# A change to a kernel

A Trainium2 kernel in Tile for eight cores. Each change is traced through the code before it is run; then its result is given, and at the end why.

## The inputs

From the reference program:

~~~python
kernel_name = 'mk_xattn_ffn_d1_seqx_r8_bc0f2d'
~~~

The reference program's inputs, by name, type and shape, before any split over the cores:

~~~text
x: bfloat16 [16, 128, 256]
ctx_2048: bfloat16 [16, 128, 256]
L0_xattn_time_decay: bfloat16 [256]
L0_xattn_time_first: bfloat16 [256]
L0_ffn_gate_w: bfloat16 [704, 256]
L0_ffn_up_w: bfloat16 [704, 256]
L0_ffn_down_w: bfloat16 [256, 704]
L0_ffn_gate_s: bfloat16 [704]
L0_ffn_up_s: bfloat16 [704]
L0_ffn_down_s: bfloat16 [256]
~~~

## The kernel

This version passes the check below.

~~~python
import concourse.bass as bass
import concourse.tile as tile
from concourse import mybir
from concourse.libnrt import (
    PhysicalAddress,
    get_dma_mask_from_physical,
    logical_to_physical_core_id,
)
BF = mybir.dt.bfloat16
F32 = mybir.dt.float32
ACTF = mybir.ActivationFunctionType
ALU = mybir.AluOpType
ET = mybir.EngineType
EPS = 1e-5
NS = 88
CN = [120, 120, 116, 116, 116, 116]
CO = [0, 120, 240, 356, 472, 588]
GROUPS = [[1, 2, 3], [4, 5, 6, 7]]
def input_shard_spec():
    s = ("core_a", "core_b", "hbm")
    return {
        "x": (s, None, None),
        "ctx_2048": (s, None, None),
        "L0_ffn_gate_w": (s, None),
        "L0_ffn_up_w": (s, None),
        "L0_ffn_down_w": (s, None),
        "L0_ffn_gate_s": (s,),
        "L0_ffn_up_s": (s,),
        "L0_ffn_down_s": (s,),
    }
def kernel(tc, ins, outs):
    nc = tc.nc
    x, ctx = ins["x"], ins["ctx_2048"]
    td, tf = ins["L0_xattn_time_decay"], ins["L0_xattn_time_first"]
    gw, uw, dw = ins["L0_ffn_gate_w"], ins["L0_ffn_up_w"], ins["L0_ffn_down_w"]
    gs, us, ds = ins["L0_ffn_gate_s"], ins["L0_ffn_up_s"], ins["L0_ffn_down_s"]
    out = outs[0]
    ve, sc, gp, pe, sy = nc.vector, nc.scalar, nc.gpsimd, nc.tensor, nc.sync
    B2 = range(2)
    with (
        tc.sbuf_pool(name="sb", bufs=1) as sb,
        tc.psum_pool(name="ps", bufs=1) as ps,
        tc.manual_schedule(engines={ET.PE, ET.DVE, ET.Activation, ET.SP, ET.Pool}),
    ):
        def T(shape, dt, name):
            return sb.tile(shape, dt, name=name)
        xt = [T([128, 256], BF, f"xt{b}") for b in B2]
        ct = T([128, 2, 256], BF, "ct")
        gun = T([NS, 2, 256], BF, "gun")
        dn = T([32, 708], BF, "dn")
        tdc, tdr, tfr = T([128, 2], BF, "tdc"), T([1, 256], BF, "tdr"), T([1, 256], BF, "tfr")
        gst, ust, dst_ = T([NS, 1], BF, "gst"), T([NS, 1], BF, "ust"), T([32, 1], BF, "dst")
        mineG, mineD = T([128, 4, NS], BF, "mineG"), T([120, 6 * 32], BF, "mineD")
        allG, allD = T([128, 4, 8, NS], BF, "allG"), T([120, 8, 6 * 32], BF, "allD")
        every = [T([128, 7, 256], BF, f"every{b}") for b in B2]
        mine = [T([128, 256], BF, f"mine{b}") for b in B2]
        I2, negI = T([128, 2, 128], BF, "I2"), T([128, 128], BF, "negI")
        I = I2[:, 0, :]
        I1 = I2[:, 1, :]
        sc.preload_act_table_set("natural_log_exp_and_others")
        sy.dma_start(out=xt[0][:], in_=x[0])
        sc.dma_start(out=tdr[:], in_=td[:].rearrange("(a c) -> a c", a=1))
        sy.dma_start(out=xt[1][:], in_=x[1])
        sc.dma_start(out=tdc[:], in_=td[:].rearrange("(a p) -> p a", p=128))
        sy.dma_start(out=ct[:], in_=ctx[:, :, :].rearrange("b p c -> p b c"))
        sy.dma_start(out=tfr[:], in_=tf[:].rearrange("(a c) -> a c", a=1))
        sy.dma_start(out=gun[:, 0, :], in_=gw[:, :])
        sy.dma_start(out=gun[:, 1, :], in_=uw[:, :])
        sy.dma_start(out=dn[:, 0:704], in_=dw[:, :])
        Z = T([128, 512], BF, "Z")
        ve.memset(Z[:], 0.0)
        ve.memset(I2[:], 0.0)
        ve.memset(negI[:], 0.0)
        gp.affine_select(out=I2[:], in_=I2[:], compare_op=ALU.not_equal, fill=1.0, base=0,
                         pattern=[[0, 2], [-1, 128]], channel_multiplier=1)
        gp.affine_select(out=negI[:], in_=negI[:], compare_op=ALU.not_equal, fill=-1.0, base=0,
                         pattern=[[-1, 128]], channel_multiplier=1)
        gp.dma_start(out=gst[:], in_=gs[:].rearrange("(p a) -> p a", a=1))
        gp.dma_start(out=ust[:], in_=us[:].rearrange("(p a) -> p a", a=1))
        gp.dma_start(out=dst_[:], in_=ds[:].rearrange("(p a) -> p a", a=1))
        epst = T([128, 1], F32, "epst")
        nhalf = T([128, 1], F32, "nhalf")
        ve.memset(epst[:], EPS)
        ve.memset(nhalf[:], -0.5)
        one, none = T([1, 128], BF, "one"), T([1, 128], BF, "none")
        ve.memset(one[:], 1.0)
        ve.memset(none[:], -1.0)
        At = [T([128, 2, 129], BF, f"At{b}") for b in B2]
        Bt = [T([128, 2, 129], BF, f"Bt{b}") for b in B2]
        Gv = [T([128, 2, 129], BF, f"Gv{b}") for b in B2]
        FG = [T([128, 2, 2, 129], F32, f"FG{b}") for b in B2]
        Pt = [T([128, 2, 129], BF, f"Pt{b}") for b in B2]
        Et = [T([128, 2, 128], BF, f"Et{b}") for b in B2]
        for b in B2:
            ve.memset(FG[b][:, :, :, 0:1], 0.0)
            ve.memset(Gv[b][:, :, 0:1], 0.0)
            ve.memset(Pt[b][:, :, 0:1], 0.0)
            ve.memset(Et[b][:, :, 0:1], 1.0)
        ve.memset(dn[:, 704:708], 0.0)
        wdec = T([128, 2], F32, "wdec")
        er, eh, el = T([1, 256], F32, "er"), T([1, 256], BF, "eh"), T([1, 256], BF, "el")
        with tc.collective(replica_groups=[list(range(8))],
                           shared_outs=[allG[:], allD[:], every[0][:], every[1][:]],
                           sems=3 + len(GROUPS)) as cc:
            stt = {}
            def stats(src, nm):
                st, mv = T([128, 6], F32, f"st{nm}"), T([128, 2], F32, f"mv{nm}")
                ve.bn_stats(out=st[:], in_=src)
                ve.bn_aggr(out=mv[:], in_=st[:])
                stt[nm] = mv
            def rstd_act(nm):
                rs, mv = T([128, 1], F32, f"rs{nm}"), stt[nm]
                sc.activation(rs[:], mv[:, 1:2], ACTF.Ln, bias=epst[:, 0:1])
                sc.activation(rs[:], rs[:], ACTF.Exp, scale=-0.5)
                stt[nm + "r"] = rs
            def rstd_pool(nm):
                rs, mv = T([128, 1], F32, f"rs{nm}"), stt[nm]
                ve.tensor_scalar(out=rs[:], in0=mv[:, 1:2], scalar1=EPS, scalar2=None, op0=ALU.add)
                gp.tensor_tensor(out=rs[:], in0=rs[:], in1=nhalf[:], op=ALU.pow)
                stt[nm + "r"] = rs
            def norm(src, dst, nm):
                ve.tensor_scalar(out=dst, in0=src, scalar1=stt[nm][:, 0:1], scalar2=stt[nm + "r"][:, 0:1],
                                 op0=ALU.subtract, op1=ALU.mult)
            def mm(o, l, r, start=False):
                pe.matmul(o, lhsT=l, rhs=r, start=start, stop=True, skip_group_check=True)
            kt = [T([128, 256], BF, f"kt{b}") for b in B2]
            vT = T([128, 2, 2, 128], BF, "vT")
            def bank(name, tag, shape=(128, 2, 2, 128), dt=F32):
                return ps.tile(list(shape), dt, name=name, tag=tag, bufs=1)
            names = []
            def busy(n, name="p5", w=256):
                t = bank(f"busy{len(names)}", name, (128, 512))
                names.append(t)
                for _ in range(n):
                    mm(t[:, 0:w], Z[:, 0:128], Z[:, 0:w], start=True)
            busy(7, "p3", 512)
            X0 = [bank("X00", "p0", (128, 2, 128)), bank("X01", "p1", (128, 2, 128))]
            X1 = bank("X1", "p3")
            XF = [X0, [X1[:, 0], X1[:, 1]]]
            XE = [bank("XE0", "p2"), bank("XE1", "p4")]
            def kT(b):
                for c in B2:
                    mm(XF[b][c][:, 1, :], kt[b][:, c * 128:(c + 1) * 128], I, start=(b == 0 or c == 0))
                for c in B2:
                    mm(XE[b][:, 0, c, :], kt[b][:, c * 128:(c + 1) * 128], I, start=(c == 0))
            def wF(b, c):
                s = slice(c * 128, (c + 1) * 128)
                mm(XF[b][c][:, 0, :], eh[:, s], none[:])
                mm(XF[b][c][:, 0, :], el[:, s], none[:])
            def uE(b):
                for c in B2:
                    mm(XE[b][:, 0, c, :], tfr[:, c * 128:(c + 1) * 128], one[:])
            def vTr():
                vps = bank("vps", "p5", (128, 2, 2, 128), BF)
                for b in B2:
                    for c in B2:
                        pe.transpose(vps[:, b, c, :], ct[:, b, c * 128:(c + 1) * 128], I)
                return vps
            def scanP(b, c):
                ve.tensor_tensor_scan(Pt[b][:, c, 1:129], wdec[:, c:c + 1].to_broadcast([128, 128]),
                                      XF[b][c][:, 1, :], -1e38, ALU.add, ALU.max)
            def diffs(b, c):
                mm(XF[b][c][:, 0, :], I, Pt[b][:, c, 0:128])
                mm(XF[b][c][:, :, :], negI[:], Pt[b][:, c:c + 1, 1:129].to_broadcast([128, 2, 128]))
            def diffE(b):
                mm(XE[b][:, 0], negI[:], Pt[b][:, :, 0:128])
            Ev = [T([128, 2, 128], BF, f"Ev{b}") for b in B2]
            N = [T([128, 2, 128], BF, f"N{b}") for b in B2]
            LD = [T([128, 2, 128], F32, f"LD{b}") for b in B2]
            R = [T([128, 2, 128], BF, f"R{b}") for b in B2]
            yT = [T([128, 2, 128], BF, f"yT{b}") for b in B2]
            def expFG(b, c):
                sc.activation(FG[b][:, :, c, 1:129], XF[b][c][:, :, :], ACTF.Exp)
            def expE(b):
                sc.activation(Et[b][:, :, 1:128], XE[b][:, 0, :, 1:128], ACTF.Exp)
            def gv(b, c):
                gp.tensor_mul(out=Gv[b][:, c, 1:129], in0=FG[b][:, 1, c, 1:129], in1=vT[:, b, c, :])
            def ev(b):
                gp.tensor_mul(out=Ev[b][:], in0=Et[b][:], in1=vT[:, b])
            def flat(ap):
                return ap.rearrange("p c t -> p (c t)")
            def scan(dst, d1, b):
                ve.tensor_tensor_scan(flat(dst[b][:]), flat(FG[b][:, 0]), flat(d1), 0.0, ALU.mult, ALU.add)
            def scanc(dst, d1, b, c):
                ve.tensor_tensor_scan(dst[b][:, c], FG[b][:, 0, c], d1[:, c], 0.0, ALU.mult, ALU.add)
            def emin(b):
                ve.tensor_scalar(out=Et[b][:], in0=Et[b][:], scalar1=float(2.0 ** 60), scalar2=None, op0=ALU.min)
            def den(b):
                mm(XE[b][:, 1], I, Et[b][:])
                mm(XE[b][:, 1], I, Bt[b][:, :, 0:128])
            def recip(b):
                sc.activation(LD[b][:], XE[b][:, 1], ACTF.Ln)
                sc.activation(R[b][:], LD[b][:], ACTF.Exp, scale=-1.0)
            def num(b):
                ve.tensor_tensor(out=N[b][:], in0=At[b][:, :, 0:128], in1=Ev[b][:], op=ALU.add)
            def yy(b):
                ve.tensor_tensor(out=yT[b][:], in0=N[b][:], in1=R[b][:], op=ALU.mult)
            gps, dps = bank("gps", "p6", (128, 4, NS)), bank("dps", "p7", (128, 6, 32))
            ht = [T([128, 256], BF, f"ht{b}") for b in B2]
            hT = T([128, 2, 2, 128], BF, "hT")
            hd = T([128, 6, 2, 128], BF, "hd")
            acc = []
            def resid(b):
                acc.append(bank(f"acc{b}", f"p{6 + b}", (128, 256)))
                mm(acc[b][:], I, xt[b][:], start=True)
            def addy(b):
                for c in B2:
                    mm(acc[b][:, c * 128:(c + 1) * 128], yT[b][:, c, :], I)
            def hTr(b):
                hp = bank(f"hp{b}", "p5", (128, 2, 128), BF)
                for c in B2:
                    pe.transpose(hp[:, c, :], ht[b][:, c * 128:(c + 1) * 128], I)
                return hp
            gflat = allG[:].rearrange("p g r k -> p g (r k)")
            gut = {}
            def gate_up(b, p):
                n = CN[2 * p]
                gu = bank(f"gu{b}{p}", f"p{(3 * b + p) % 5}")
                gut[b, p] = gu
                first = True
                for q in B2:
                    for jj in B2:
                        o = CO[2 * p + jj]
                        for c in B2:
                            mm(gu[0:n, q, jj, :], gflat[:, 2 * q + c, o:o + n], hT[:, b, c, :], start=first)
                            first = False
            def silu(b, p):
                n = CN[2 * p]
                sg = sb.tile([128, 2, 128], BF, name="sg", bufs=3)
                sc.activation(sg[0:n], gut[b, p][0:n, 0], ACTF.Silu)
                ve.tensor_tensor(out=hd[0:n, 2 * p:2 * p + 2, b, :], in0=gut[b, p][0:n, 1], in1=sg[0:n], op=ALU.mult)
            def down(b, p):
                for jj in B2:
                    j = 2 * p + jj
                    n = CN[j]
                    mm(acc[b][:], hd[0:n, j, b, :], allD[0:n, :, j * 32:j * 32 + 32])
            stats(xt[0][:], "a0")
            sc.activation(er[:], tdr[:], ACTF.Exp)
            rstd_act("a0")
            sc.activation(eh[:], tdr[:], ACTF.Exp)
            sc.activation(wdec[:], tdc[:], ACTF.Exp)
            gp.tensor_scalar(out=wdec[:], in0=wdec[:], scalar1=-1.0, scalar2=None, op0=ALU.mult)
            gp.tensor_sub(out=el[:], in0=er[:], in1=eh[:])
            norm(xt[0][:], kt[0][:], "a0")
            stats(xt[1][:], "a1")
            rstd_act("a1")
            kT(0)
            uE(0)
            vps = vTr()
            sc.copy(out=vT[:, 0], in_=vps[:, 0])
            sc.copy(out=vT[:, 1], in_=vps[:, 1])
            scanP(0, 0)
            scanP(0, 1)
            norm(xt[1][:], kt[1][:], "a1")
            for c in B2:
                wF(0, c)
                diffs(0, c)
            diffE(0)
            dg = T([NS, 2, NS], BF, "dg")
            dd = T([32, 32], BF, "dd")
            for q, s in enumerate((gst, ust)):
                gp.tensor_mul(out=dg[:, q, :], in0=I[0:NS, 0:NS], in1=s[:].to_broadcast([NS, NS]))
            gp.tensor_mul(out=dd[:], in0=I[0:32, 0:32], in1=dst_[:].to_broadcast([32, 32]))
            kT(1)
            uE(1)
            expFG(0, 0)
            expFG(0, 1)
            expE(0)
            gv(0, 0)
            gv(0, 1)
            for q in B2:
                for c in B2:
                    mm(gps[:, 2 * q + c, :], gun[:, q, c * 128:(c + 1) * 128], dg[:, q, :], start=(q + c == 0))
            for j in range(6):
                mm(dps[0:120, j, :], dn[:, CO[j]:CO[j] + 120], dd[:], start=(j == 0))
            sc.copy(out=mineG[:], in_=gps[:])
            gi = cc.remote_dma_broadcast_einops(allG[:], mineG[:], remote_sem=cc.sems[0], repeat="R p g k -> S p g R k")
            scanc(Bt, FG[0][:, 1], 0, 0)
            scanP(1, 0)
            scanc(Bt, FG[0][:, 1], 0, 1)
            scanP(1, 1)
            emin(0)
            ev(0)
            busy(4)
            for c in B2:
                wF(1, c)
            for c in B2:
                diffs(1, c)
            diffE(1)
            den(0)
            sc.copy(out=mineD[:], in_=dps[0:120].rearrange("p j d -> p (j d)"))
            expFG(1, 0)
            expFG(1, 1)
            expE(1)
            recip(0)
            gv(1, 0)
            gv(1, 1)
            di = cc.remote_dma_broadcast_einops(allD[:], mineD[:], remote_sem=cc.sems[1], repeat="R p f -> S p R f")
            resid(0)
            resid(1)
            busy(4)
            scan(At, Gv[0][:], 0)
            num(0)
            emin(1)
            ev(1)
            scan(Bt, FG[1][:, 1], 1)
            den(1)
            busy(2)
            yy(0)
            addy(0)
            busy(8)
            recip(1)
            scan(At, Gv[1][:], 1)
            stats(acc[0][:], "b0")
            rstd_act("b0")
            sc.preload_act_table_set("silu_and_others")
            num(1)
            yy(1)
            addy(1)
            busy(3)
            norm(acc[0][:], ht[0][:], "b0")
            hp = hTr(0)
            stats(acc[1][:], "b1")
            rstd_pool("b1")
            ve.tensor_copy(out=hT[:, 0], in_=hp[:])
            busy(5, "p4")
            cc.wait_inc(cc.sems[0], gi, acquire=[allG[:]])
            cc.wait_inc(cc.sems[1], di, acquire=[allD[:]])
            gate_up(0, 0)
            norm(acc[1][:], ht[1][:], "b1")
            silu(0, 0)
            gate_up(0, 1)
            hp = hTr(1)
            ve.tensor_copy(out=hT[:, 1], in_=hp[:])
            gate_up(0, 2)
            silu(0, 1)
            gate_up(1, 0)
            silu(0, 2)
            down(0, 0)
            down(0, 1)
            gate_up(1, 1)
            silu(1, 0)
            down(0, 2)
            gate_up(1, 2)
            silu(1, 1)
            sc.copy(out=mine[0][:], in_=acc[0][:])
            down(1, 0)
            silu(1, 2)
            down(1, 1)
            down(1, 2)
            ve.tensor_copy(out=mine[1][:], in_=acc[1][:])
            ov = out[:, :, :].rearrange("(r b) p c -> b p r c", b=2)
            for arm in tc.SwitchCoreId([ET.Pool, ET.SP], n=256):
                r = arm.logical % 8
                tgt = logical_to_physical_core_id(arm.logical - r, arm.node_id_4, trn_type="TRN2")
                pa = PhysicalAddress.from_phys(tgt, node_id=arm.node_id_4)
                if r == 0:
                    sy.dma_start(out=ov[0][:, 0:1, :], in_=mine[0][:].rearrange("p (a c) -> p a c", a=1))
                    cc.wait_inc(cc.sems[2], 8 * 7, acquire=[every[0][:]])
                    sy.dma_start(out=ov[0][:, 1:8, :], in_=every[0][:])
                    sy.dma_start(out=ov[1][:, 0:1, :], in_=mine[1][:].rearrange("p (a c) -> p a c", a=1))
                    for i, g in enumerate(GROUPS):
                        s, e = g[0] - 1, g[-1]
                        cc.wait_inc(cc.sems[3 + i], 8 * len(g), acquire=[every[1][:, s:e]])
                        sy.dma_start(out=ov[1][:, s + 1:e + 1, :], in_=every[1][:, s:e, :])
                    continue
                avail = get_dma_mask_from_physical(arm.pa.phys, tgt)
                engs = [e for e in range(16) if avail >> e & 1]
                mask = sum(1 << e for e in engs[:8])
                for b in B2:
                    sem = cc.sems[2] if b == 0 else cc.sems[3 + [r in g for g in GROUPS].index(True)]
                    cc.remote_dma(every[b][:, r - 1, :], mine[b][:], remote_sem=sem,
                                  pid=pa.pnc, routing_id=pa.rid, dma_engine_mask=mask)
~~~

## The check

Each version is built for the chip and then run in the instruction-level simulator with its race detector on. The run must end, and the outputs must be finite and agree with the reference within bounds. A version can fail by a data race, a semaphore race, a deadlock, NaN or inf, wrong values, a read of memory that it has not written, or a refusal by the build. The simulator fills memory that was never written with NaN and refuses most reads of bytes that still belong to an earlier tile. Tile gives a tile its slot at its first write; tiles of one tag take their slots in the order in which the code first writes them, while other ready work may be reordered; a deadlock over slots is found when the kernel is built.

## Change 1, to the kernel above

~~~diff
--- before.py
+++ after.py
@@ -15,7 +15,6 @@
 NS = 88
 CN = [120, 120, 116, 116, 116, 116]
 CO = [0, 120, 240, 356, 472, 588]
-GROUPS = [[1, 2, 3], [4, 5, 6, 7]]
 def input_shard_spec():
     s = ("core_a", "core_b", "hbm")
     return {
@@ -52,28 +51,26 @@
         gst, ust, dst_ = T([NS, 1], BF, "gst"), T([NS, 1], BF, "ust"), T([32, 1], BF, "dst")
         mineG, mineD = T([128, 4, NS], BF, "mineG"), T([120, 6 * 32], BF, "mineD")
         allG, allD = T([128, 4, 8, NS], BF, "allG"), T([120, 8, 6 * 32], BF, "allD")
-        every = [T([128, 7, 256], BF, f"every{b}") for b in B2]
+        every = [T([128, 8, 256], BF, f"every{b}") for b in B2]
         mine = [T([128, 256], BF, f"mine{b}") for b in B2]
-        I2, negI = T([128, 2, 128], BF, "I2"), T([128, 128], BF, "negI")
-        I = I2[:, 0, :]
-        I1 = I2[:, 1, :]
+        I, negI = T([128, 128], BF, "I")[:], T([128, 128], BF, "negI")[:]
         sc.preload_act_table_set("natural_log_exp_and_others")
         sy.dma_start(out=xt[0][:], in_=x[0])
         sc.dma_start(out=tdr[:], in_=td[:].rearrange("(a c) -> a c", a=1))
         sy.dma_start(out=xt[1][:], in_=x[1])
         sc.dma_start(out=tdc[:], in_=td[:].rearrange("(a p) -> p a", p=128))
+        sy.dma_start(out=tfr[:], in_=tf[:].rearrange("(a c) -> a c", a=1))
         sy.dma_start(out=ct[:], in_=ctx[:, :, :].rearrange("b p c -> p b c"))
-        sy.dma_start(out=tfr[:], in_=tf[:].rearrange("(a c) -> a c", a=1))
         sy.dma_start(out=gun[:, 0, :], in_=gw[:, :])
         sy.dma_start(out=gun[:, 1, :], in_=uw[:, :])
         sy.dma_start(out=dn[:, 0:704], in_=dw[:, :])
         Z = T([128, 512], BF, "Z")
         ve.memset(Z[:], 0.0)
-        ve.memset(I2[:], 0.0)
-        ve.memset(negI[:], 0.0)
-        gp.affine_select(out=I2[:], in_=I2[:], compare_op=ALU.not_equal, fill=1.0, base=0,
-                         pattern=[[0, 2], [-1, 128]], channel_multiplier=1)
-        gp.affine_select(out=negI[:], in_=negI[:], compare_op=ALU.not_equal, fill=-1.0, base=0,
+        ve.memset(I, 0.0)
+        ve.memset(negI, 0.0)
+        gp.affine_select(out=I, in_=I, compare_op=ALU.not_equal, fill=1.0, base=0,
+                         pattern=[[-1, 128]], channel_multiplier=1)
+        gp.affine_select(out=negI, in_=negI, compare_op=ALU.not_equal, fill=-1.0, base=0,
                          pattern=[[-1, 128]], channel_multiplier=1)
         gp.dma_start(out=gst[:], in_=gs[:].rearrange("(p a) -> p a", a=1))
         gp.dma_start(out=ust[:], in_=us[:].rearrange("(p a) -> p a", a=1))
@@ -101,7 +98,7 @@
         er, eh, el = T([1, 256], F32, "er"), T([1, 256], BF, "eh"), T([1, 256], BF, "el")
         with tc.collective(replica_groups=[list(range(8))],
                            shared_outs=[allG[:], allD[:], every[0][:], every[1][:]],
-                           sems=3 + len(GROUPS)) as cc:
+                           sems=5) as cc:
             stt = {}
             def stats(src, nm):
                 st, mv = T([128, 6], F32, f"st{nm}"), T([128, 2], F32, f"mv{nm}")
@@ -134,45 +131,43 @@
                 for _ in range(n):
                     mm(t[:, 0:w], Z[:, 0:128], Z[:, 0:w], start=True)
             busy(7, "p3", 512)
-            X0 = [bank("X00", "p0", (128, 2, 128)), bank("X01", "p1", (128, 2, 128))]
-            X1 = bank("X1", "p3")
-            XF = [X0, [X1[:, 0], X1[:, 1]]]
+            XF = [[bank(f"X{b}{c}", t, (128, 2, 128)) for c, t in enumerate(ts)]
+                  for b, ts in enumerate((("p0", "p1"), ("p3", "p6")))]
             XE = [bank("XE0", "p2"), bank("XE1", "p4")]
-            def kT(b):
-                for c in B2:
-                    mm(XF[b][c][:, 1, :], kt[b][:, c * 128:(c + 1) * 128], I, start=(b == 0 or c == 0))
-                for c in B2:
-                    mm(XE[b][:, 0, c, :], kt[b][:, c * 128:(c + 1) * 128], I, start=(c == 0))
-            def wF(b, c):
-                s = slice(c * 128, (c + 1) * 128)
-                mm(XF[b][c][:, 0, :], eh[:, s], none[:])
-                mm(XF[b][c][:, 0, :], el[:, s], none[:])
-            def uE(b):
-                for c in B2:
-                    mm(XE[b][:, 0, c, :], tfr[:, c * 128:(c + 1) * 128], one[:])
-            def vTr():
-                vps = bank("vps", "p5", (128, 2, 2, 128), BF)
-                for b in B2:
-                    for c in B2:
-                        pe.transpose(vps[:, b, c, :], ct[:, b, c * 128:(c + 1) * 128], I)
+            gps, dps = bank("gps", "p0", (128, 4, NS)), bank("dps", "p1", (128, 6, 32))
+            def kTw(b):
+                for c in B2:
+                    s = slice(c * 128, (c + 1) * 128)
+                    mm(XF[b][c][:, 1, :], kt[b][:, s], negI, start=True)
+                    mm(XF[b][c][:, 0, :], eh[:, s], one[:])
+                    mm(XF[b][c][:, 0, :], el[:, s], one[:])
+            def kTu(b):
+                for c in B2:
+                    s = slice(c * 128, (c + 1) * 128)
+                    mm(XE[b][:, 0, c, :], kt[b][:, s], negI, start=(c == 0))
+                    mm(XE[b][:, 0, c, :], tfr[:, s], none[:])
+            def vTr(b):
+                vps = bank(f"vps{b}", "p5", (128, 2, 128), BF)
+                for c in B2:
+                    pe.transpose(vps[:, c, :], ct[:, b, c * 128:(c + 1) * 128], I)
                 return vps
             def scanP(b, c):
                 ve.tensor_tensor_scan(Pt[b][:, c, 1:129], wdec[:, c:c + 1].to_broadcast([128, 128]),
-                                      XF[b][c][:, 1, :], -1e38, ALU.add, ALU.max)
+                                      XF[b][c][:, 1, :], 1e38, ALU.add, ALU.min)
             def diffs(b, c):
                 mm(XF[b][c][:, 0, :], I, Pt[b][:, c, 0:128])
-                mm(XF[b][c][:, :, :], negI[:], Pt[b][:, c:c + 1, 1:129].to_broadcast([128, 2, 128]))
+                mm(XF[b][c][:, :, :], negI, Pt[b][:, c:c + 1, 1:129].to_broadcast([128, 2, 128]))
             def diffE(b):
-                mm(XE[b][:, 0], negI[:], Pt[b][:, :, 0:128])
+                mm(XE[b][:, 0], negI, Pt[b][:, :, 0:128])
             Ev = [T([128, 2, 128], BF, f"Ev{b}") for b in B2]
             N = [T([128, 2, 128], BF, f"N{b}") for b in B2]
             LD = [T([128, 2, 128], F32, f"LD{b}") for b in B2]
             R = [T([128, 2, 128], BF, f"R{b}") for b in B2]
             yT = [T([128, 2, 128], BF, f"yT{b}") for b in B2]
             def expFG(b, c):
-                sc.activation(FG[b][:, :, c, 1:129], XF[b][c][:, :, :], ACTF.Exp)
+                sc.activation(FG[b][:, :, c, 1:129], XF[b][c][:, :, :], ACTF.Exp, scale=-1.0)
             def expE(b):
-                sc.activation(Et[b][:, :, 1:128], XE[b][:, 0, :, 1:128], ACTF.Exp)
+                sc.activation(Et[b][:, :, 1:128], XE[b][:, 0, :, 1:128], ACTF.Exp, scale=-1.0)
             def gv(b, c):
                 gp.tensor_mul(out=Gv[b][:, c, 1:129], in0=FG[b][:, 1, c, 1:129], in1=vT[:, b, c, :])
             def ev(b):
@@ -195,7 +190,6 @@
                 ve.tensor_tensor(out=N[b][:], in0=At[b][:, :, 0:128], in1=Ev[b][:], op=ALU.add)
             def yy(b):
                 ve.tensor_tensor(out=yT[b][:], in0=N[b][:], in1=R[b][:], op=ALU.mult)
-            gps, dps = bank("gps", "p6", (128, 4, NS)), bank("dps", "p7", (128, 6, 32))
             ht = [T([128, 256], BF, f"ht{b}") for b in B2]
             hT = T([128, 2, 2, 128], BF, "hT")
             hd = T([128, 6, 2, 128], BF, "hd")
@@ -207,7 +201,7 @@
                 for c in B2:
                     mm(acc[b][:, c * 128:(c + 1) * 128], yT[b][:, c, :], I)
             def hTr(b):
-                hp = bank(f"hp{b}", "p5", (128, 2, 128), BF)
+                hp = bank(f"hp{b}", "p5" if b else "p3", (128, 2, 128), BF)
                 for c in B2:
                     pe.transpose(hp[:, c, :], ht[b][:, c * 128:(c + 1) * 128], I)
                 return hp
@@ -215,7 +209,7 @@
             gut = {}
             def gate_up(b, p):
                 n = CN[2 * p]
-                gu = bank(f"gu{b}{p}", f"p{(3 * b + p) % 5}")
+                gu = bank(f"gu{b}{p}", f"p{(0, 1, 2, 4, 3, 0)[3 * b + p]}")
                 gut[b, p] = gu
                 first = True
                 for q in B2:
@@ -234,40 +228,38 @@
                     j = 2 * p + jj
                     n = CN[j]
                     mm(acc[b][:], hd[0:n, j, b, :], allD[0:n, :, j * 32:j * 32 + 32])
+            dg = T([NS, 2, NS], BF, "dg")
+            dd = T([32, 32], BF, "dd")
             stats(xt[0][:], "a0")
             sc.activation(er[:], tdr[:], ACTF.Exp)
             rstd_act("a0")
-            sc.activation(eh[:], tdr[:], ACTF.Exp)
+            ve.tensor_copy(out=eh[:], in_=er[:])
+            gp.tensor_sub(out=el[:], in0=er[:], in1=eh[:])
+            stats(xt[1][:], "a1")
             sc.activation(wdec[:], tdc[:], ACTF.Exp)
-            gp.tensor_scalar(out=wdec[:], in0=wdec[:], scalar1=-1.0, scalar2=None, op0=ALU.mult)
-            gp.tensor_sub(out=el[:], in0=er[:], in1=eh[:])
+            rstd_act("a1")
             norm(xt[0][:], kt[0][:], "a0")
-            stats(xt[1][:], "a1")
-            rstd_act("a1")
-            kT(0)
-            uE(0)
-            vps = vTr()
-            sc.copy(out=vT[:, 0], in_=vps[:, 0])
-            sc.copy(out=vT[:, 1], in_=vps[:, 1])
-            scanP(0, 0)
-            scanP(0, 1)
-            norm(xt[1][:], kt[1][:], "a1")
-            for c in B2:
-                wF(0, c)
-                diffs(0, c)
-            diffE(0)
-            dg = T([NS, 2, NS], BF, "dg")
-            dd = T([32, 32], BF, "dd")
             for q, s in enumerate((gst, ust)):
                 gp.tensor_mul(out=dg[:, q, :], in0=I[0:NS, 0:NS], in1=s[:].to_broadcast([NS, NS]))
             gp.tensor_mul(out=dd[:], in0=I[0:32, 0:32], in1=dst_[:].to_broadcast([32, 32]))
-            kT(1)
-            uE(1)
+            kTw(0)
+            scanP(0, 0)
+            scanP(0, 1)
+            kTu(0)
+            vps = vTr(0)
+            sc.copy(out=vT[:, 0], in_=vps[:])
+            norm(xt[1][:], kt[1][:], "a1")
+            diffs(0, 0)
             expFG(0, 0)
+            gv(0, 0)
+            diffs(0, 1)
             expFG(0, 1)
+            gv(0, 1)
+            diffE(0)
             expE(0)
-            gv(0, 0)
-            gv(0, 1)
+            kTw(1)
+            vps = vTr(1)
+            kTu(1)
             for q in B2:
                 for c in B2:
                     mm(gps[:, 2 * q + c, :], gun[:, q, c * 128:(c + 1) * 128], dg[:, q, :], start=(q + c == 0))
@@ -275,40 +267,38 @@
                 mm(dps[0:120, j, :], dn[:, CO[j]:CO[j] + 120], dd[:], start=(j == 0))
             sc.copy(out=mineG[:], in_=gps[:])
             gi = cc.remote_dma_broadcast_einops(allG[:], mineG[:], remote_sem=cc.sems[0], repeat="R p g k -> S p g R k")
+            sc.copy(out=vT[:, 1], in_=vps[:])
+            busy(2)
             scanc(Bt, FG[0][:, 1], 0, 0)
             scanP(1, 0)
+            diffs(1, 0)
+            expFG(1, 0)
             scanc(Bt, FG[0][:, 1], 0, 1)
             scanP(1, 1)
             emin(0)
             ev(0)
-            busy(4)
-            for c in B2:
-                wF(1, c)
-            for c in B2:
-                diffs(1, c)
+            diffs(1, 1)
+            expFG(1, 1)
+            gv(1, 0)
+            gv(1, 1)
             diffE(1)
             den(0)
+            busy(4)
+            recip(0)
+            expE(1)
             sc.copy(out=mineD[:], in_=dps[0:120].rearrange("p j d -> p (j d)"))
-            expFG(1, 0)
-            expFG(1, 1)
-            expE(1)
-            recip(0)
-            gv(1, 0)
-            gv(1, 1)
             di = cc.remote_dma_broadcast_einops(allD[:], mineD[:], remote_sem=cc.sems[1], repeat="R p f -> S p R f")
+            scan(At, Gv[0][:], 0)
+            num(0)
+            scan(Bt, FG[1][:, 1], 1)
+            yy(0)
             resid(0)
             resid(1)
-            busy(4)
-            scan(At, Gv[0][:], 0)
-            num(0)
+            addy(0)
             emin(1)
             ev(1)
-            scan(Bt, FG[1][:, 1], 1)
             den(1)
-            busy(2)
-            yy(0)
-            addy(0)
-            busy(8)
+            busy(6)
             recip(1)
             scan(At, Gv[1][:], 1)
             stats(acc[0][:], "b0")
@@ -323,13 +313,13 @@
             stats(acc[1][:], "b1")
             rstd_pool("b1")
             ve.tensor_copy(out=hT[:, 0], in_=hp[:])
-            busy(5, "p4")
+            busy(5)
             cc.wait_inc(cc.sems[0], gi, acquire=[allG[:]])
             cc.wait_inc(cc.sems[1], di, acquire=[allD[:]])
             gate_up(0, 0)
+            gate_up(0, 1)
             norm(acc[1][:], ht[1][:], "b1")
             silu(0, 0)
-            gate_up(0, 1)
             hp = hTr(1)
             ve.tensor_copy(out=hT[:, 1], in_=hp[:])
             gate_up(0, 2)
@@ -348,26 +338,32 @@
             silu(1, 2)
             down(1, 1)
             down(1, 2)
-            ve.tensor_copy(out=mine[1][:], in_=acc[1][:])
-            ov = out[:, :, :].rearrange("(r b) p c -> b p r c", b=2)
-            for arm in tc.SwitchCoreId([ET.Pool, ET.SP], n=256):
+            sc.copy(out=mine[1][:, 0:128], in_=acc[1][:, 0:128])
+            ve.tensor_copy(out=mine[1][:, 128:256], in_=acc[1][:, 128:256])
+            H = 64
+            for arm in tc.SwitchCoreId([ET.Pool], n=256):
                 r = arm.logical % 8
+                if r == 0:
+                    continue
                 tgt = logical_to_physical_core_id(arm.logical - r, arm.node_id_4, trn_type="TRN2")
                 pa = PhysicalAddress.from_phys(tgt, node_id=arm.node_id_4)
-                if r == 0:
-                    sy.dma_start(out=ov[0][:, 0:1, :], in_=mine[0][:].rearrange("p (a c) -> p a c", a=1))
-                    cc.wait_inc(cc.sems[2], 8 * 7, acquire=[every[0][:]])
-                    sy.dma_start(out=ov[0][:, 1:8, :], in_=every[0][:])
-                    sy.dma_start(out=ov[1][:, 0:1, :], in_=mine[1][:].rearrange("p (a c) -> p a c", a=1))
-                    for i, g in enumerate(GROUPS):
-                        s, e = g[0] - 1, g[-1]
-                        cc.wait_inc(cc.sems[3 + i], 8 * len(g), acquire=[every[1][:, s:e]])
-                        sy.dma_start(out=ov[1][:, s + 1:e + 1, :], in_=every[1][:, s:e, :])
-                    continue
                 avail = get_dma_mask_from_physical(arm.pa.phys, tgt)
                 engs = [e for e in range(16) if avail >> e & 1]
                 mask = sum(1 << e for e in engs[:8])
-                for b in B2:
-                    sem = cc.sems[2] if b == 0 else cc.sems[3 + [r in g for g in GROUPS].index(True)]
-                    cc.remote_dma(every[b][:, r - 1, :], mine[b][:], remote_sem=sem,
-                                  pid=pa.pnc, routing_id=pa.rid, dma_engine_mask=mask)
+                to = dict(pid=pa.pnc, routing_id=pa.rid, dma_engine_mask=mask)
+                cc.remote_dma(every[0][:, r, :], mine[0][:], remote_sem=cc.sems[2], **to)
+                cc.remote_dma(every[1][0:H, r, :], mine[1][0:H, :], remote_sem=cc.sems[3], **to)
+            bi = cc.remote_dma_broadcast_einops(every[1][H:128], mine[1][H:128, :], remote_sem=cc.sems[4],
+                                                repeat="R p f -> S p R f")
+            ov = out[:, :, :].rearrange("(r b) p c -> b p r c", b=2)
+            for arm in tc.SwitchCoreId([ET.Pool, ET.SP], n=256):
+                if arm.logical % 8:
+                    continue
+                sy.dma_start(out=ov[0][:, 0:1, :], in_=mine[0][:].rearrange("p (a c) -> p a c", a=1))
+                cc.wait_inc(cc.sems[2], 8 * 7, acquire=[every[0][:]])
+                sy.dma_start(out=ov[0][:, 1:8, :], in_=every[0][:, 1:8, :])
+                sy.dma_start(out=ov[1][0:H, 0:1, :], in_=mine[1][0:H, :].rearrange("p (a c) -> p a c", a=1))
+                cc.wait_inc(cc.sems[3], 8 * 7, acquire=[every[1][0:H]])
+                sy.dma_start(out=ov[1][0:H, 1:8, :], in_=every[1][0:H, 1:8, :])
+            cc.wait_inc(cc.sems[4], bi, acquire=[every[1][H:128]])
+            sy.dma_start(out=ov[1][H:128], in_=every[1][H:128])
~~~

### Trace

1. Hunks in order:
   - `GROUPS` goes.
   - `every` grows from 7 to 8 slots.
   - `I` and `negI` become plain APs, and the `tfr` load moves ahead of `ct`.
   - Semaphores: 3+2 becomes 5.
   - `X1` splits into two banks, p3 and p6. `gps` and `dps` move from p6/p7 to p0/p1.
   - Signs of k, w, u and P flip. The scan becomes min, and Exp takes `scale=-1.0`.
   - `vps` becomes two tiles in p5, and `hp0` moves to p3. The gate/up tags become 0,1,2,4,3,0.
   - The early and middle schedule is reordered, and `wdec` loses its negation.
   - `mine[1]` is copied in halves by two engines.
   - The gather becomes remote DMAs plus a broadcast of partitions 64 to 127.

2. Names. `T(...)[:]` gives an AP, so `I[0:NS, 0:NS]` and `negI` as rhs are ordinary slices. `I1` had no user. `affine_select` writes [128,128] with the pattern `[[-1, 128]]`, after a memset of the same tile. Every reader of `I` comes after it, so the identities are written first.

3. Is the sign algebra consistent?
   - `kTw` gives X1 = -k, and X0 = +w from `eh` and `el` times `one`.
   - The scan with positive `wdec` computes P' = min(P'+w, -k), which is -max(P-w, k), so P' = -P. The start value 1e38 mirrors -1e38.
   - `diffs` gives X0 = w + P'prev - P'cur, the negative of the old -w + Pprev - Pcur. X1 becomes -k - P'cur, the negative of k - P.
   - Exp with scale -1 returns the old F and G.
   - `kTu` gives -k - u, and `diffE` adds -P'prev, so the negated exponent is k + u - Pprev.
   - Column 0 of `Pt` is 0 in both versions, and 0 is its own negative.

   The values agree.

4. Do the start flags still protect the sums? Each X tile now owns a bank. The first matmul on `[:, 1, :]` has start=True, which clears the bank's bits. By the Trainium skill's PSUM page, the next flagless matmul on `[:, 0, :]` overwrites, and later ones add. In `kTu` only c=0 starts. At c=1 the columns hold cleared bits, so the -k matmul overwrites and the u matmul adds. `den` on `XE[b][:, 1]` meets clear bits for `Et`, then adds `Bt`. No second start falls into an open group.

5. Tags, in first-write order:
   - p0: X00, gps, gu00, gu12. p1: X01, dps, gu01.
   - p2: XE0, gu02. p4: XE1, gu10.
   - p3: busy0, X10, hp0, gu11.
   - p5: vps0, vps1, the busy tiles, hp1.
   - p6: X11, acc0. p7: acc1.

   Eight tags of one bank fill PSUM exactly.

6. Can a slot wait turn into a cycle?
   - `gps` waits for `expFG(0, 0)`, and `dps` for `expFG(0, 1)`. Both precede on ACT and need only diffs issued earlier on PE.
   - vps1 waits for the copy of vps0, which ACT does before `expFG(0, 0)`. `busy(2)` waits for the second copy, whose ACT predecessors are `expE(0)` and the `mineG` copy, all fed by earlier PE work.
   - acc0 waits for `expFG(1, 1)`, fed by `scanP(1, 1)` and `diffs(1, 1)`, earlier everywhere.
   - hp0 waits for X10, long read. gu01 waits for the `mineD` copy, already issued on ACT.
   - gu11 waits for the `hT[:, 0]` copy, before the gate/up phase on DVE. gu12 waits for `silu(0, 0)`, which needs only gu00.

   No edge points forward.

7. Middle schedule across engines. DVE runs stats a0, eh copy, stats a1, norm a0. The eh copy needs `er`, ACT's first compute. ACT then does rstd a0, `wdec`, rstd a1, with stats a1 available. On Pool, `ev(0)` needs `emin(0)`, and gv(1) needs `expFG(1, *)` and `vT[:, 1]`, copied earlier. `yy(0)` needs `recip(0)`, whose `den(0)` uses Bt0 and Et0 from earlier DVE lines. `resid(0)` precedes `addy(0)`, so the starting matmul is still first in the bank. `emin(1)` needs `expE(1)`, fed by `diffE(1)`. The chain advances.

8. Does the split copy of `acc[1]` collide? `sc.copy` reads columns 0 to 127 and `ve.tensor_copy` reads 128 to 255 of one bank. The PSUM page says two engines reading one bank and quadrant collide. Both go through the single tile `acc1`, however, and Tile orders any same-bank pair of two engines within one tensor. The two copies run in turn, and both write `mine[1]` before Pool reads it.

9. Gather counts. Cores 1 to 7 send to `every[0][:, r, :]` and `every[1][0:H, r, :]`, with an eight-engine mask as before. Semaphores 2 and 3 each see seven senders, matching `8 * 7`. For 64 partitions the mask still selects eight engines. The last index, r=7, is inside the 8 slots. Core 0 reads slots 1:8 and takes slot 0 from `mine`, so the unwritten slot 0 of `every[0]` and of the lower half of `every[1]` is never read.

10. The broadcast. `mine[1][H:128]` is [64,256] and the target is [64,8,256], which fits "R p f -> S p R f", the form used for `allD`. Every core contributes, its own slot included, as `allD` requires for `down`. Semaphore 4 has only this user, and `wait_inc(cc.sems[4], bi, ...)` acquires exactly partitions 64 to 127 before the last output DMA. The remote DMAs touch 0 to 63 of `every[1]`, so the regions are disjoint.

11. Who writes `out`? Core 0 writes batch 0 fully and batch 1 rows 0:64 inside its arm, then 64:128 outside, so coverage is complete. The last DMA runs on all cores. If `out` were one shared tensor, eight cores would write the same bytes unordered. The printed lines do not define its placement: `outs[0]` reaches each core's kernel as its own argument, and there is no shared output declaration. That leaves a residual doubt and no shown fault.

12. Switch arms. The first switch lists Pool only, and its arms hold only remote DMAs. The r=0 arm is empty. The second lists Pool and SP, with `sy` DMAs and waits as in the former core-0 arm. Each semaphore index is below 5.

13. Weighing: algebra, bits, tags, order and counts all close. The riskiest new access is the output from `every[1][H:128]`, closed by `cc.wait_inc(cc.sems[4], bi, acquire=[every[1][H:128]])`. The split read of `acc[1]` is closed by Tile's ordering within a tensor. The all-core output write is the remaining uncertainty. The forecast is a pass.

Verdict before the run: it passes the check (chance of passing: 77 in 100).

### Result

The version passed the check.

## Why change 1 passed

A near version failed with a semaphore race:

~~~text
concourse.bass_interp.WorkerRaceCondition: Worker process crashed during simulation: 2 (exit code 1), 3 (exit code 1), 4 (exit code 1), 5 (exit code 1), 6 (exit code 1), 7 (exit code 1), 8 (exit code 1)
Worker 2 raised bass_rust.SemaphoreRace: SP (I-5278) waits for semaphore $105 collective_4_88 >= 16, which counts Pool (I-1537) (incremented it to 22), but core 0 (I-923), which incremented it to 2, is not ordered after it: on hardware it may land before the wait and be what the wait sees instead.
(The other workers' errors are in this exception's `raised`, and on stderr.)
~~~

From that version to this one:

~~~diff
--- before.py
+++ after.py
@@ -366,4 +366,4 @@
                 cc.wait_inc(cc.sems[3], 8 * 7, acquire=[every[1][0:H]])
                 sy.dma_start(out=ov[1][0:H, 1:8, :], in_=every[1][0:H, 1:8, :])
-                cc.wait_inc(cc.sems[4], bi, acquire=[every[1][H:128]])
-                sy.dma_start(out=ov[1][H:128], in_=every[1][H:128])
+            cc.wait_inc(cc.sems[4], bi, acquire=[every[1][H:128]])
+            sy.dma_start(out=ov[1][H:128], in_=every[1][H:128])
~~~

The easiest place to break is the count on `cc.sems[4]`. The broadcast with `repeat="R p f -> S p R f"` is a push: each of the eight senders adds 2, so every core's semaphore gains 16. The near version declared the wait only inside core 0's arm. As called here, `cc.wait_inc` executes nothing by itself, but a total announced in one arm is padded up on the other arms at the join. A pad of 16 on cores 1 to 7 then shares the slot with the 16 that the eight senders add, so a wait for 16 there can be met by a mixture of the two.

The message fits: SP waits for >= 16, counting Pool (I-1537), which raised the value to 22. Eight pushes of 2 alone stop at 16, so 22 includes the pad: 16 on top of three senders, 3 × 2 = 6. Core 0's increment to 2 is ordered neither after the wait nor after the increment that the wait counted. Seven workers, 2 to 8, are named; worker 1, likely core 0, is not.

In the passing version `cc.wait_inc(cc.sems[4], bi, acquire=[every[1][H:128]])` stands after the switch, so all cores announce the same count and that slot needs no padding. `cc.sems[2]` and `cc.sems[3]` stay in the arm safely: their increments are sent only to `tgt`, core 0, so none reaches a padded core. The padding is how the tools build the join; the message shows its effect.

On a chip. No chip run of this version is shown, and a pass in the simulator leaves that open.

The trace in hindsight. Step 10 decided the case: it found that every core contributes and that the wait acquires partitions 64 to 127 before the last output DMA. Step 13 named that line as the riskiest access. Neither step asked what a wait inside core 0's arm does to the other cores' counts, so the position after the switch was noted without its reason, and step 12 passed the arm waits on `cc.sems[2]` and `cc.sems[3]` only as "in the former core-0 arm".



Step 11 rested on `out`'s placement, which is not printed. The pass settles that doubt for the check: the output write on all cores raised no race.

To carry over. When a wait on a collective's semaphore sits inside a per-core arm, check whether remote increments to that semaphore also reach cores whose arm does not announce it, since the join pads those cores' counts.
